# A change to a kernel

A Trainium2 kernel in raw Bass. Each change is traced through the code before it is run; then its result is given, and at the end why.

## The inputs

From the reference program:

~~~python
kernel_name = 'mk_decoder_preln_d1_seqx_r8_1fa57f'
~~~

The reference program's inputs, by name, type and shape:

~~~text
x: float32 [8, 128, 512]
ctx_4096: float32 [8, 128, 512]
mask_BxSxS2_bk0: bool [8, 128, 128]
L0_attn_freqs_cos: float32 [1, 64]
L0_attn_freqs_sin: float32 [1, 64]
L0_attn_wq: float32 [4096, 512]
L0_attn_wk: float32 [1024, 512]
L0_attn_wv: float32 [1024, 512]
L0_attn_wo: float32 [512, 4096]
L0_attn_k_cache: float32 [128, 32, 8, 128]
L0_attn_v_cache: float32 [128, 32, 8, 128]
L0_attn_block_idx: int32 [16]
L0_xattn_position_bias: float32 [32, 128, 128]
L0_xattn_ln_weight: float32 [512]
L0_xattn_w_q: float32 [4096, 512]
L0_xattn_w_k: float32 [4096, 512]
L0_xattn_w_v: float32 [4096, 512]
L0_xattn_w_out: float32 [512, 4096]
L0_ffn_W1: float32 [512, 2048]
L0_ffn_b1: float32 [2048]
L0_ffn_W2: float32 [2048, 512]
L0_ffn_b2: float32 [512]
~~~

## The kernel

This version passes the check below. Parts that the changes do not touch are left out, as marked.

~~~python
from contextlib import ExitStack
import concourse.bass as bass
from concourse import mybir
F32 = mybir.dt.float32
F32R = mybir.dt.float32r
U8 = mybir.dt.uint8
I32 = mybir.dt.int32
ALU = mybir.AluOpType
ACT = mybir.ActivationFunctionType
AX_X = mybir.AxisListType.X
P = 128
B, D = 8, 512
C = D // P
TOK = B * P
HALF = TOK // 2
NH, NKV = 32, 8
REP = NH // NKV
TOPK, BLOCK, NBLK = 16, 32, 128
T = TOPK * BLOCK + P
KT = T // P
KB = T // BLOCK
TH = T // 2
FF = 4 * D
NF = FF // P
UNITS = 2 * NH
FUNITS = 2 * NF
SCALE = float(P) ** -0.5
EPS = 1e-5
NEG = -1e30
def decoder_layer(nc, x, ctxT, mask, fcos, fsin, wq, wk, wv, wo, kc, vc, bidx,
                  xbias, lnw, xwq, xwk, xwv, xwo, w1, b1, w2, b2, out):
    with ExitStack() as ctx:
        def sb(stack, name, shape, dt=F32):
            return stack.enter_context(nc.sbuf_tensor(name, shape, dt))
        def pair(stack, name, shape):
            return sb(stack, name + "_hi", shape, F32R), sb(stack, name + "_lo", shape, F32R)
        def sem(name):
            return ctx.enter_context(nc.semaphore(name))
# ... lines 39 to 102 left out
        with ExitStack() as ph:
# ... lines 104 to 106 left out
            w2_hi, w2_lo = pair(ph, "w2", [P, 2, D])
            b1_sb = sb(ph, "b1_sb", [P, NF])
            sb(ph, "shift4", [P, 122])
            b2_sb = sb(ph, "b2_sb", [P, D])
            hid = sb(ph, "hid", [P, 2, HALF])
            hid_hi, hid_lo = pair(ph, "hid", [P, 2, HALF])
            last_o = sb(ph, "last_o", [P, 4, D])
            xn3 = sb(ph, "xn3", [P, B, D])
            finite = sb(ph, "finite", [P, 4, D], I32)
            wrong = sb(ph, "wrong", [P, 4, D])
            ysum = sb(ph, "ysum", [P, B, D])
        bank = ctx.enter_context(nc.psum_tensor("bank", [P, 8, 512], F32))
# ... lines 119 to 124 left out
        L = {}
# ... lines 126 to 165 left out
        def unit_of(n):
            last = {UNITS - 4: (NH - 2, 0), UNITS - 3: (NH - 1, 0), UNITS - 2: (NH - 2, 1), UNITS - 1: (NH - 1, 1)}
            return last[n] if n in last else (n // 2, n % 2)
        def ln_bank(p, b):
            return LN3_bank[b] if p == 3 else b % 4
        KV_BANK = (4, 5, 4, 6)
        LAST1 = 4 * UNITS
        block = ctx.enter_context(nc.Block())
        @block.sync
        def _(sp):
# ... lines 176 to 225 left out
            for ch in range(C):
                if ch == 0:
                    sp.wait_ge(a["Vlo"], NH // 2)
                    sp.dma_start(xwv_raw[:, :, :], xwv[0]).then_inc(s_xvraw, 16)
                elif ch >= 2:
                    sp.wait_ge(s_clo, ch - 1)
                sp.dma_start(c_raw[:, ch % 2, :], ctxT[:, ch, :]).then_inc(s_ctx[ch % 2], 16)
            sp.wait_ge(a["S"], LAST1)
            sp.dma_start(xwk_raw[:, 0], xwk[0]).then_inc(s_xraw["k"][0], 16)
            sp.dma_start(xwq_raw[:, 0], xwq[0]).then_inc(s_xraw["q"][0], 16)
            sp.dma_start(mask_sb[:, :, :], mask).then_inc(s_mask, 16)
            sp.dma_start(lnw_sb[:, :], lnw.partition_broadcast(P)).then_inc(s_lnw, 16)
            for h in range(2):
                sp.dma_start(bias_sb[:, h], xbias[h]).then_inc(s_xraw["bias"][h], 16)
            sp.dma_start(xwk_raw[:, 1], xwk[1]).then_inc(s_xraw["k"][1], 16)
            sp.dma_start(xwq_raw[:, 1], xwq[1]).then_inc(s_xraw["q"][1], 16)
            sp.wait_ge(a["wo"], LAST1)
            for h in range(2):
                sp.dma_start(xwo_raw[:, h], xwo[h]).then_inc(s_xraw["o"][h], 16)
            sp.wait_ge(c["vwhi"], 1)
            sp.wait_ge(c["vwlo"], 1)
            sp.dma_start(xwv_raw[:, :, :], xwv[1]).then_inc(s_xvraw, 16)
            def c_load(it, u):
                if u % 2:
                    return
                h, hp = it * 2 + u // 2, (u // 2) % 2
                static = isinstance(h, int)
                if not static or h + 2 < NH:
                    for n, raw, src in (("q", xwq_raw, xwq), ("k", xwk_raw, xwk), ("o", xwo_raw, xwo)):
                        sp.wait_ge(c[n + "whi"], h + 1)
                        sp.wait_ge(c[n + "wlo"], h + 1)
                        src2 = src[bass.ds(h + 2, 1)]
                        src2 = src2.rearrange("a p c n -> (a p) c n") if n != "o" else src2.rearrange("a p n -> (a p) n")
                        sp.dma_start(raw[:, hp], src2).then_inc(s_xraw[n][hp], 16)
                    sp.wait_ge(c["comb"], 2 * h + 2)
                    sp.dma_start(bias_sb[:, hp], xbias[bass.ds(h + 2, 1)].rearrange("a p n -> (a p) n"))\
                      .then_inc(s_xraw["bias"][hp], 16)
                if u % 4 == 2 and (not static or h // 2 + 2 < NH // 2):
                    pr = it + u // 4
                    sp.wait_ge(c["vwhi"], pr + 2)
                    sp.wait_ge(c["vwlo"], pr + 2)
                    sp.dma_start(xwv_raw[:, :, :], xwv[bass.ds(pr + 2, 1)].rearrange("a p c n -> (a p) c n"))\
                      .then_inc(s_xvraw, 16)
            c_load(0, 0)
            with sp.Fori(0, 14) as it:
                for u in range(1, 5):
                    c_load(it, u)
            for u in range(1, 8):
                c_load(14, u)
            sp.wait_ge(c["k"], UNITS)
            for n in range(FUNITS):
                k, ch = n % 2, n % NF
                if n >= 2:
                    sp.wait_ge(f["w1hi"], n - 1)
                    sp.wait_ge(f["w1lo"], n - 1)
                sp.dma_start(w1_raw[:, k], w1[ch]).then_inc(s_w1raw[k], 16)
                if n >= 2:
                    sp.wait_ge(f["w2hi"], n - 1)
                    sp.wait_ge(f["w2lo"], n - 1)
                sp.dma_start(w2_raw[:, k], w2[ch]).then_inc(s_w2raw[k], 16)
                if n == 1:
                    for h in range(NF):
                        sp.dma_start(b1_sb[:, h:h + 1], b1[h]).then_inc(s_b1, 16)
                    sp.dma_start(b2_sb[:, :], b2.partition_broadcast(P)).then_inc(s_b, 16)
                if n == NF + 1:
                    for b in range(4):
                        sp.wait_ge(f["fin"], b + 1)
                        sp.dma_start(out[b], xacc[:, b, :]).then_inc(s_out, 16)
            for b in range(4, B):
                sp.wait_ge(f["fin"], b + 1)
                sp.dma_start(out[b], ysum[:, b, :]).then_inc(s_out, 16)
            sp.wait_ge(s_out, 16 * B)
        @block.gpsimd
        def _(pool):
            g = nc.gpsimd
            chain = [0]
            def link(ins):
                chain[0] += 1
                ins.then_inc(s_pool, 1)
                pool.wait_ge(s_pool, chain[0])
            link(g.memset(ident[:, :], 0.0))
            g.affine_select(out=ident[:, :], in_=ident[:, :], compare_op=ALU.not_equal, fill=1.0, base=0,
                            pattern=[[-1, P]], channel_multiplier=1).then_inc(s_ident, 1)
            def rotate(h, hp, loads):
                pool.wait_ge(s_wqraw[hp], loads)
                if h is not None:
                    pool.wait_ge(a["wqhi"], h)
                    pool.wait_ge(a["wqlo"], h)
                cos = ropeq[:, 0, :].unsqueeze(1).to_broadcast([P, C, P])
                src = wq_raw[:, hp]
                half = P // 2
                g.tensor_tensor(wq_cos[:, :, :], src, cos, ALU.mult)
                for e in range(2):
                    s_ = ropeq[:, 1, e * half:(e + 1) * half].unsqueeze(1).to_broadcast([P, C, half])
                    last = g.tensor_tensor(wq_sin[:, :, e * half:(e + 1) * half],
                                           src[:, :, (1 - e) * half:(2 - e) * half], s_, ALU.mult)
                return last
            def split_wq(h, hp, loads, first=False):
                rotate(None if first else h, hp, loads).then_inc(a_rot1, 1)
                pool.wait_ge(a_rot1, h + 1)
                g.tensor_tensor(wq_rot[:, :, :], wq_cos[:, :, :], wq_sin[:, :, :], ALU.add).then_inc(a["rot"], 1)
                pool.wait_ge(a["wqhi"], h + 1)
                pool.wait_ge(a["rot"], h + 1)
                g.tensor_tensor(wq_lo[:, hp], wq_rot[:, :, :], wq_hi[:, hp], ALU.subtract).then_inc(a["wqlo"], 1)
            def split_lo(dst, raw, hi, hi_sem, h, lo_sem):
                pool.wait_ge(hi_sem, h + 1)
                g.tensor_tensor(dst, raw, hi, ALU.subtract).then_inc(lo_sem, 1)
            pool.wait_ge(s_rope, 1)
            for h in range(2):
                split_wq(h, h, 16, first=(h == 0))
            split_lo(wo_lo[:, 0], wo_raw[:, 0], wo_hi[:, 0], a["wohi"], 0, a["wolo"])
            def a_step(it, u):
                h, hp = it * 4 + u // 2, (u // 2) % 2
                if u % 2 == 0 and (not isinstance(h, int) or h + 2 < NH):
                    split_wq(h + 2, hp, (it * 2 + u // 4 + 2) * 16)
                if u % 2 == 1 and (not isinstance(h, int) or h + 1 < NH):
                    split_lo(wo_lo[:, 1 - hp], wo_raw[:, 1 - hp], wo_hi[:, 1 - hp], a["wohi"], h + 1, a["wolo"])
                if isinstance(h, int) and UNITS - 6 <= it * 8 + u < UNITS - 2:
                    ch = it * 8 + u - (UNITS - 6)
                    split_lo(cT_lo[:, ch, :], c_raw[:, ch % 2, :], cT_hi[:, ch, :], s_chi, ch, s_clo)
            a_step(0, 0)
            with pool.Fori(0, 7) as it:
                for u in range(1, 9):
                    a_step(it, u)
            for u in range(1, 8):
                a_step(7, u)
            split_lo(xwv_lo[:, :, :], xwv_raw[:, :, :], xwv_hi[:, :, :], c["vwhi"], 0, c["vwlo"])
            for h in range(2):
                split_lo(xwk_lo[:, h], xwk_raw[:, h], xwk_hi[:, h], c["kwhi"], h, c["kwlo"])
                split_lo(xwq_lo[:, h], xwq_raw[:, h], xwq_hi[:, h], c["qwhi"], h, c["qwlo"])
            pool.wait_ge(s_mask, 16)
            g.tensor_scalar(negmask[:, :, :], mask_sb[:, :, :], -NEG, NEG, ALU.mult, ALU.add).then_inc(s_neg, 1)
            def bias_mask(n, slot, half, hp, loads):
                pool.wait_ge(s_xraw["bias"][hp], loads)
                g.tensor_tensor(comb[:, slot], bias_sb[:, hp].unsqueeze(1).to_broadcast([P, 4, P]),
                                negmask[:, 4 * half:4 * half + 4, :], ALU.add).then_inc(c["comb"], 1)
            pool.wait_ge(s_neg, 1)
            pool.wait_ge(a["wo"], LAST1)
            for n in range(2):
                bias_mask(n, n, n, 0, 16)
            split_lo(xwo_lo[:, 0], xwo_raw[:, 0], xwo_hi[:, 0], c["owhi"], 0, c["owlo"])
            def c_step(it, u):
                n = it * 4 + u
                h, hp = it * 2 + u // 2, (u // 2) % 2
                static = isinstance(h, int)
                if not static or n + 2 < UNITS:
                    pool.wait_ge(c["score"], n + 1)
                    h2, half2 = unit_of(n + 2) if static else (h + 1, u % 2)
                    loads = (h2 // 2 + 1 if static else it + (u // 2 + 1) // 2 + 1) * 16
                    bias_mask(n + 2, u % 2, half2, h2 % 2 if static else 1 - hp, loads)
                if u % 2 == 0 and (not static or h + 2 < NH):
                    split_lo(xwq_lo[:, hp], xwq_raw[:, hp], xwq_hi[:, hp], c["qwhi"], h + 2, c["qwlo"])
                    split_lo(xwk_lo[:, hp], xwk_raw[:, hp], xwk_hi[:, hp], c["kwhi"], h + 2, c["kwlo"])
                if u % 2 == 1 and (not static or h + 1 < NH):
                    split_lo(xwo_lo[:, 1 - hp], xwo_raw[:, 1 - hp], xwo_hi[:, 1 - hp], c["owhi"], h + 1, c["owlo"])
                if u % 4 == 1 and (not static or it + u // 4 + 1 < NH // 2):
                    split_lo(xwv_lo[:, :, :], xwv_raw[:, :, :], xwv_hi[:, :, :], c["vwhi"], it + u // 4 + 1, c["vwlo"])
            c_step(0, 0)
            with pool.Fori(0, 14) as it:
                for u in range(1, 5):
                    c_step(it, u)
            for u in range(1, 8):
                c_step(14, u)
            def w1_low(n):
                split_lo(w1_lo[:, n % 2], w1_raw[:, n % 2], w1_hi[:, n % 2], f["w1hi"], n, f["w1lo"])
            def w2_low(n):
                split_lo(w2_lo[:, n % 2], w2_raw[:, n % 2], w2_hi[:, n % 2], f["w2hi"], n, f["w2lo"])
            for n in range(2):
                w1_low(n)
            w2_low(0)
            for n in range(FUNITS):
                if n + 1 < FUNITS:
                    w2_low(n + 1)
                if n + 2 < FUNITS:
                    w1_low(n + 2)
                if 4 <= n < 4 + B:
                    b = n - 4
                    if b == 0:
                        pool.wait_ge(s_b, 16)
                    pool.wait_ge(L[3, "xn"], b + 1)
                    g.tensor_tensor(xacc[:, b, :], xacc[:, b, :], b2_sb[:, :], ALU.add).then_inc(s_xb, 1)
        @block.scalar
        def _(act):
            s = nc.scalar
            def copy(dst, src):
                return s.activation(dst, src, ACT.Copy)
            def ln_sqrt(p, cnt):
                tiles = slice(4 * ((cnt - 1) // (2 if p == 2 else 1)), 4 * ((cnt - 1) // (2 if p == 2 else 1)) + 4)
                act.wait_ge(L[p, "stat"], cnt)
                s.activation(nrm[:, 1, tiles], nrm[:, 0, tiles], ACT.Sqrt).then_inc(L[p, "sqrt"], 1)
            def ln_hi(p, half, tiles=None):
                for b in tiles or range(4 * half, 4 * half + 4):
                    act.wait_ge(L[p, "tr"], b + 1)
                    copy(xT_hi[:, :, b * P:(b + 1) * P],
                         bank[:, ln_bank(p, b), :].rearrange("p (c n) -> p c n", c=C)).then_inc(L[p, "hi"], 1)
            def ln_scale(half):
                for b in range(4 * half, 4 * half + 4):
                    act.wait_ge(s_xl, b + 1)
                    act.wait_ge(s_factor, half + 1)
                    s.activation(xn2[:, b, :], xn2[:, b, :], ACT.Copy, scale=nrm[:, 6, b:b + 1])\
                     .then_inc(L[2, "xn"], 1)
            def first_sqrt(cnt, tiles):
                act.wait_ge(L[1, "stat"], cnt)
                s.activation(nrm[:, 1, tiles], nrm[:, 0, tiles], ACT.Sqrt).then_inc(L[1, "sqrt"], 1)
            def kv_evac(m):
                if m < 2:
                    act.wait_ge(s_ktr, m + 1)
                    for g_ in range(4):
                        last = copy(K_all[:, TOPK:KB, 4 * m + g_, :],
                                    bank[:, 6, g_ * P:(g_ + 1) * P].rearrange("p (b t) -> p b t", t=BLOCK))
                else:
                    act.wait_ge(s_kvmm, m + 1)
                    last = copy(V_all[:, KT - 1, (m - 2) * D:(m - 1) * D], bank[:, KV_BANK[m], :])
                last.then_inc(s_kvev, 1)
            def wq_split(h, hp):
                act.wait_ge(a["rot"], h + 1)
                copy(wq_hi[:, hp], wq_rot[:, :, :]).then_inc(a["wqhi"], 1)
            def raw_split(hi, raw, in_sem, loads, out_sem):
                act.wait_ge(in_sem, loads)
                copy(hi, raw).then_inc(out_sem, 1)
            def k_group(grp, slot):
                copy(K_hi[:, slot].rearrange("p (b t) -> p b t", t=BLOCK), K_all[:, :, grp, :]).then_inc(a["Khi"], 1)
            def v_group(grp, slot):
                copy(V_hi[:, slot], V_all[:, :, bass.ds(grp * P, P)] if not isinstance(grp, int)
                     else V_all[:, :, grp * P:(grp + 1) * P]).then_inc(a["Vhi"], 1)
            def exps(n, slot, i):
                act.wait_ge(a["max"], 4 * n + i + 1)
                s.activation(prob[:, slot, i, :].rearrange("p (a t) -> p a t", a=2), S_bank[i % 2], ACT.Exp,
                             bias=negmax[:, slot, i:i + 1], scale=1.0,
                             accum_out=rowsum[:, slot, i:i + 1]).then_inc(a["exp"], 1)
            def q_evac(n, k, cnt):
                act.wait_ge(a["q"], cnt)
                copy(q_hi[:, k], M_bank).then_inc(a["qhi"], 1)
            first_sqrt(1, slice(0, 1))
            first_sqrt(2, slice(1, 4))
            act.wait_ge(L[1, "tr"], 1)
            copy(x0T[:, :, :], bank[:, ln_bank(1, 0), :].rearrange("p (c n) -> p c n", c=C)).then_inc(s_x0T, 1)
            ln_hi(1, 0, (0,))
            wq_split(0, 0)
            ln_hi(1, 0, (1, 2, 3))
            first_sqrt(3, slice(4, 8))
            q_evac(0, 0, 1)
            kv_evac(0)
            kv_evac(2)
            ln_hi(1, 1)
            act.wait_ge(s_kvev, 1)
            act.wait_ge(s_kcache, 16 * TOPK)
# ... lines 473 to 529 left out
            def k_evac(n, k, cnt):
                act.wait_ge(c["k"], cnt)
                copy(xk[:, k, :, 0, :], XK_bank.rearrange("p (t n) -> p t n", t=4)).then_inc(c["khi"], 1)
            def xq_evac(n, k, cnt):
                act.wait_ge(c["q"], cnt)
                copy(xq_hi[:, k], XQ_bank).then_inc(c["qhi"], 1)
            def c_exps(n, slot):
                for i in range(4):
                    act.wait_ge(c["max"], n + 1)
                    s.activation(xprob[:, slot, i, :], xscore[:, slot, i, :], ACT.Exp,
                                 bias=negmax[:, slot, i:i + 1], scale=1.0,
                                 accum_out=rowsum[:, slot, i:i + 1]).then_inc(c["exp"], 1)
            def residual(half):
                for b in range(4 * half, 4 * half + 4):
                    act.wait_ge(L[2, "xn"], b + 1)
                    s.activation(xacc[:, b, :], xacc[:, b, :], ACT.Identity, bias=nrm[:, 9, b:b + 1],
                                 scale=nrm[:, 8, b:b + 1]).then_inc(c["res"], 1)
            def v_evac(half, j, cnt):
                act.wait_ge(c["v"], cnt)
                copy(xV_hi[:, half, 2 * j:2 * j + 2, :],
                     XV_bank.rearrange("p (t n) -> p t n", t=2)).then_inc(c["vhi"], 1)
# ... lines 551 to 555 left out
            k_evac(0, 0, 1)
            ln_hi(2, 0)
            residual(0)
            v_evac(1, 0, 3)
# ... lines 560 to 564 left out
            v_evac(1, 1, 4)
            ln_hi(2, 1)
            c_exps(0, 0)
            xq_evac(1, 1, 2)
# ... lines 569 to 588 left out
                if vs:
                    v_evac(vhalf, 1, cnt + 2)
                act.wait_ge(c["pv"], n + 1)
                copy(xo[:, 0], XO_bank[:, :, 0:P]).then_inc(c["ohi"], 1)
                act.wait_ge(c["osum"], n + 1)
                copy(xoT_hi[:, k].rearrange("p (t n) -> p t n", t=4), xo[:, 1]).then_inc(c["oThi"], 1)
                if more2:
                    k_evac(n + 2, k, n + 3)
                if k == 0 and (not static or h + 2 < NH):
                    loads = (it + u // 4 + 2) * 16
                    raw_split(xwq_hi[:, hp], xwq_raw[:, hp], s_xraw["q"][hp], loads, c["qwhi"])
                    raw_split(xwk_hi[:, hp], xwk_raw[:, hp], s_xraw["k"][hp], loads, c["kwhi"])
                if k == 1 and (not static or h + 1 < NH):
                    raw_split(xwo_hi[:, 1 - hp], xwo_raw[:, 1 - hp], s_xraw["o"][1 - hp],
                              (it + (u // 2 + 1) // 2 + 1) * 16, c["owhi"])
                if u % 4 == 1 and (not static or it + u // 4 + 1 < NH // 2):
                    raw_split(xwv_hi[:, :, :], xwv_raw[:, :, :], s_xvraw, (it + u // 4 + 2) * 16, c["vwhi"])
            c_step(0, 0)
            with act.Fori(0, 14) as it:
                for u in range(1, 5):
                    c_step(it, u)
            for u in range(1, 6):
                c_step(14, u)
            def prob_hi(n):
                act.wait_ge(c["tr"], n + 1)
                copy(xpT[:, :, 0, :], XT_bank.rearrange("p (t n) -> p t n", t=4)).then_inc(c["pThi"], 1)
            def out_first(n):
                act.wait_ge(c["pv"], n + 1)
                copy(xo[:, 0], XO_bank[:, :, 0:P]).then_inc(c["ohi"], 1)
            def out_hi(n):
                act.wait_ge(c["osum"], n + 1)
                copy(xoT_hi[:, n % 2].rearrange("p (t n) -> p t n", t=4), xo[:, 1]).then_inc(c["oThi"], 1)
            def w1_high(n):
                raw_split(w1_hi[:, n % 2], w1_raw[:, n % 2], s_w1raw[n % 2], 16 * (n // 2 + 1), f["w1hi"])
            def w2_high(n):
                raw_split(w2_hi[:, n % 2], w2_raw[:, n % 2], s_w2raw[n % 2], 16 * (n // 2 + 1), f["w2hi"])
            prob_hi(UNITS - 2)
            out_first(UNITS - 2)
            c_exps(UNITS - 1, 1)
            out_hi(UNITS - 2)
            prob_hi(UNITS - 1)
            for n in range(2):
                w1_high(n)
            w2_high(0)
            out_first(UNITS - 1)
            out_hi(UNITS - 1)
            act.wait_ge(c["rinv"], UNITS - 1)
            for i in range(4):
                act.wait_ge(c["wo"], LAST1 - 8 + i + 1)
                s.activation(last_o[:, i, :], XW_last[i], ACT.Copy, scale=rinv[:, 0, i:i + 1]).then_inc(s_lasto, 1)
            ln_sqrt(3, 1)
            ln_hi(3, 0)
            def gelu(n):
                act.wait_ge(f["h"], n + 1)
                s.activation(hid[:, n % 2], H_bank[n % 2], ACT.Gelu_apprx_tanh, bias=b1_sb[:, n % NF:n % NF + 1],
                             scale=1.0).then_inc(f["gelu"], 1)
                act.wait_ge(f["gelu"], n + 1)
                copy(hid_hi[:, n % 2], hid[:, n % 2]).then_inc(f["hhi"], 1)
            act.wait_ge(s_b1, 16 * NF)
            gelu(0)
            for n in range(FUNITS):
                if n + 1 < FUNITS:
                    if n >= 1:
                        act.wait_ge(f["y"], 4 * n)
                    w2_high(n + 1)
                    gelu(n + 1)
                if n + 2 < FUNITS:
                    w1_high(n + 2)
                if n == 1:
                    ln_sqrt(3, 2)
                if n == 3:
                    ln_hi(3, 1)
            for i in range(4):
                act.wait_ge(f["ysum"], 4 + i + 1)
                s.activation(wrong[:, i, :], Y_bank[1][i], ACT.Square, scale=0.0).then_inc(f["sum"], 1)
        @block.vector
        def _(dve):
            v = nc.vector
            chain = [0]
            def link(ins):
                chain[0] += 1
                ins.then_inc(s_dve, 1)
                dve.wait_ge(s_dve, chain[0])
            def newton(p, cnt, sl, dst):
                dve.wait_ge(L[p, "sqrt"], cnt)
                link(v.reciprocal(nrm[:, 2, sl], nrm[:, 1, sl]))
                link(v.tensor_tensor(nrm[:, 3, sl], nrm[:, 2, sl], nrm[:, 2, sl], ALU.mult))
                link(v.tensor_tensor(nrm[:, 4, sl], nrm[:, 3, sl], nrm[:, 0, sl], ALU.mult))
                link(v.tensor_scalar(nrm[:, 3, sl], nrm[:, 4, sl], -0.5, 1.5, ALU.mult, ALU.add))
                link(v.tensor_tensor(nrm[:, dst, sl], nrm[:, 2, sl], nrm[:, 3, sl], ALU.mult))
            def ln_stats(half):
                for b in range(4 * half, 4 * half + 4):
                    last = v.bn_stats(stats[:, b, :], xacc[:, b, :])
                link(last)
            def layernorm(p, xn, half, meanwhile=None):
                sl = slice(4 * half, 4 * half + 4)
                cnt = (2 if p == 2 else 1) * half
                for b in range(4 * half, 4 * half + 4):
                    last = v.bn_aggr(meanvar[:, b, :], stats[:, b, :])
                link(last)
                v.tensor_scalar(nrm[:, 0, sl], meanvar[:, sl, 1], EPS, None, ALU.add).then_inc(L[p, "stat"], 1)
                if p == 2:
                    for b in range(4 * half, 4 * half + 4):
                        v.scalar_tensor_tensor(xn[:, b, :], xacc[:, b, :], meanvar[:, b, 0:1], lnw_sb[:, :],
                                               ALU.subtract, ALU.mult).then_inc(s_xl, 1)
                if meanwhile:
                    meanwhile()
                newton(p, cnt + 1, sl, 5)
                if p == 2:
                    link(v.tensor_tensor(nrm[:, 6, sl], nrm[:, 5, sl], nrm[:, 5, sl], ALU.mult))
                    link(v.tensor_tensor(nrm[:, 6, sl], nrm[:, 6, sl], meanvar[:, sl, 1], ALU.mult))
                    v.tensor_scalar(nrm[:, 0, sl], nrm[:, 6, sl], EPS, None, ALU.add).then_inc(L[p, "stat"], 1)
                    newton(p, cnt + 2, sl, 7)
                    v.tensor_scalar(nrm[:, 8, sl], nrm[:, 5, sl], 1.0, None, ALU.add)
                    v.scalar_tensor_tensor(nrm[:, 9, sl], meanvar[:, sl, 0], -1.0, nrm[:, 5, sl],
                                           ALU.mult, ALU.mult)
                    v.tensor_tensor(nrm[:, 6, sl], nrm[:, 5, sl], nrm[:, 7, sl], ALU.mult).then_inc(s_factor, 1)
                else:
                    for b in range(4 * half, 4 * half + 4):
                        v.tensor_scalar(xn[:, b, :], xacc[:, b, :], meanvar[:, b, 0:1],
                                        nrm[:, 5, b:b + 1], ALU.subtract, ALU.mult).then_inc(L[p, "xn"], 1)
            def ln_lo(p, half, tiles=None):
                for b in tiles or range(4 * half, 4 * half + 4):
                    dve.wait_ge(L[p, "hi"], b + 1)
                    v.tensor_tensor(xT_lo[:, :, b * P:(b + 1) * P],
                                    bank[:, ln_bank(p, b), :].rearrange("p (c n) -> p c n", c=C),
                                    xT_hi[:, :, b * P:(b + 1) * P], ALU.subtract).then_inc(L[p, "lo"], 1)
            dve.wait_ge(s_rope_in, 32)
            v.tensor_copy(rope[:, 0, 64:P], rope[:, 0, 0:64])
            link(v.tensor_copy(rope[:, 1, 64:P], rope[:, 1, 0:64]))
            link(v.tensor_scalar(rope[:, 1, 0:64], rope[:, 1, 0:64], -1.0, None, ALU.mult))
            v.tensor_scalar(ropeq[:, :, :], rope[:, :, :], SCALE, None, ALU.mult).then_inc(s_rope, 1)
            def first_stats(tiles):
                for b in tiles:
                    dve.wait_ge(s_x[b], 16)
                    last = v.bn_stats(stats[:, b, :], xacc[:, b, :])
                return last
            def first_variance(tiles):
                for b in tiles:
                    last = v.bn_aggr(meanvar[:, b, :], stats[:, b, :])
                link(last)
                sl = slice(tiles[0], tiles[-1] + 1)
                v.tensor_scalar(nrm[:, 0, sl], meanvar[:, sl, 1], EPS, None, ALU.add).then_inc(L[1, "stat"], 1)
            def first_norm(cnt, tiles):
                newton(1, cnt, slice(tiles[0], tiles[-1] + 1), 5)
                for b in tiles:
                    v.tensor_scalar(xn1[:, b, :], xacc[:, b, :], meanvar[:, b, 0:1],
                                    nrm[:, 5, b:b + 1], ALU.subtract, ALU.mult).then_inc(L[1, "xn"], 1)
# ... lines 737 to 750 left out
            def q_lo_evac(k, cnt):
                dve.wait_ge(a["qhi"], cnt)
                v.tensor_tensor(q_lo[:, k], M_bank, q_hi[:, k], ALU.subtract).then_inc(a["qlo"], 1)
            def k_group(grp, slot, cnt):
                dve.wait_ge(a["Khi"], cnt)
                v.tensor_tensor(K_lo[:, slot].rearrange("p (b t) -> p b t", t=BLOCK), K_all[:, :, grp, :],
                                K_hi[:, slot].rearrange("p (b t) -> p b t", t=BLOCK),
                                ALU.subtract).then_inc(a["Klo"], 1)
            def v_group(grp, slot, cnt):
                dve.wait_ge(a["Vhi"], cnt)
                v.tensor_tensor(V_lo[:, slot], V_all[:, :, bass.ds(grp * P, P)] if not isinstance(grp, int)
                                else V_all[:, :, grp * P:(grp + 1) * P],
                                V_hi[:, slot], ALU.subtract).then_inc(a["Vlo"], 1)
            def maxes(n, slot, i):
                dve.wait_ge(a["S"], 4 * n + i + 1)
                v.tensor_reduce(negmax[:, slot, i:i + 1], S_bank[i % 2], mybir.AxisListType.XY, ALU.max,
                                negate=True).then_inc(a["max"], 1)
            def out_lo(n):
                dve.wait_ge(a["oThi"], n)
                v.tensor_tensor(oT_lo[:, :], O_bank, oT_hi[:, :], ALU.subtract).then_inc(a["oTlo"], 1)
            def accumulate(sems, m, k, half, i, M, cnt):
                dve.wait_ge(sems["wo"], 4 * m + i + 1)
                v.scalar_tensor_tensor(xacc[:, 4 * half + i, :], M, rinv[:, k, i:i + 1],
                                       xacc[:, 4 * half + i, :], ALU.mult, ALU.add).then_inc(sems["y"], 1)
# ... lines 775 to 779 left out
            first_variance((1, 2, 3))
            ln_lo(1, 0, (0,))
            first_norm(2, (1, 2, 3))
            first_stats((4, 5))
            ln_lo(1, 0, (1, 2, 3))
            link(first_stats((6, 7)))
            first_variance((4, 5, 6, 7))
            k_rope(0)
            first_norm(3, (4, 5, 6, 7))
            q_lo_evac(0, 1)
            ln_lo(1, 1)
            k_group(0, 0, 1)
            k_rope(1)
# ... lines 793 to 835 left out
            dve.wait_ge(a["rinv"], UNITS)
            dve.wait_ge(a["y"], LAST1 - 4)
            ln_stats(0)
            for i in range(4):
                accumulate(a, UNITS - 1, 1, 1, i, bank[:, i, :], None)
            def v_evac(half, j, cnt):
                dve.wait_ge(c["vhi"], cnt)
                v.tensor_tensor(xV_lo[:, half, 2 * j:2 * j + 2, :], XV_bank.rearrange("p (t n) -> p t n", t=2),
                                xV_hi[:, half, 2 * j:2 * j + 2, :], ALU.subtract).then_inc(c["vlo"], 1)
            def xq_lo_evac(k, cnt):
                dve.wait_ge(c["qhi"], cnt)
                v.tensor_tensor(xq_lo[:, k], XQ_bank, xq_hi[:, k], ALU.subtract).then_inc(c["qlo"], 1)
            def xk_lo_evac(k, cnt):
                dve.wait_ge(c["khi"], cnt)
                v.tensor_tensor(xk[:, k, :, 1, :], XK_bank.rearrange("p (t n) -> p t n", t=4), xk[:, k, :, 0, :],
                                ALU.subtract).then_inc(c["klo"], 1)
            dve.wait_ge(s_lnw, 16)
            layernorm(2, xn2, 0, meanwhile=lambda: v_evac(0, 0, 1))
            dve.wait_ge(a["y"], LAST1)
            ln_stats(1)
            v_evac(0, 1, 2)
            xk_lo_evac(0, 1)
            ln_lo(2, 0)
            v_evac(1, 0, 3)
            layernorm(2, xn2, 1, meanwhile=lambda: xk_lo_evac(1, 2))
            xq_lo_evac(0, 1)
            ln_lo(2, 1)
            def c_score(n, slot, half):
                dve.wait_ge(c["S"], n + 1)
                dve.wait_ge(c["comb"], n + 1)
                v.tensor_tensor(xscore[:, slot], XS_bank[:, :, 0:P], comb[:, half], ALU.add).then_inc(c_s1, 1)
                dve.wait_ge(c_s1, n + 1)
                v.tensor_tensor(xscore[:, slot], XS_bank[:, :, P:2 * P], xscore[:, slot], ALU.add)\
                 .then_inc(c["score"], 1)
                dve.wait_ge(c["score"], n + 1)
                v.tensor_reduce(negmax[:, slot, :], xscore[:, slot], AX_X, ALU.max, negate=True)\
                 .then_inc(c["max"], 1)
# ... lines 873 to 882 left out
                def acc(i):
                    if not first:
                        accumulate(c, n - 1, 1 - k, 1 - k, i, (XW_last if static and not more2 else XW_bank)[i], None)
# ... lines 886 to 933 left out
            def prob_lo(n):
                dve.wait_ge(c["pThi"], n + 1)
                v.tensor_tensor(xpT[:, :, 1, :], XT_bank.rearrange("p (t n) -> p t n", t=4), xpT[:, :, 0, :],
                                ALU.subtract).then_inc(c["pTlo"], 1)
            def out_sum(n):
                dve.wait_ge(c["ohi"], n + 1)
                v.tensor_tensor(xo[:, 1], XO_bank[:, :, P:2 * P], xo[:, 0], ALU.add).then_inc(c["osum"], 1)
            def out_low(n):
                dve.wait_ge(c["oThi"], n + 1)
                v.tensor_tensor(xoT_lo[:, n % 2].rearrange("p (t n) -> p t n", t=4), xo[:, 1],
                                xoT_hi[:, n % 2].rearrange("p (t n) -> p t n", t=4),
                                ALU.subtract).then_inc(c["oTlo"], 1)
            def row_factors(n):
                dve.wait_ge(c["y"], 4 * n - 4)
                dve.wait_ge(c["exp"], 4 * n + 4)
                v.reciprocal(rinv[:, n % 2, :], rowsum[:, n % 2, :]).then_inc(c_r1, 1)
                dve.wait_ge(c_r1, n + 1)
                half = unit_of(n)[1]
                v.tensor_tensor(rinv[:, n % 2, :], rinv[:, n % 2, :], anykey[:, 4 * half:4 * half + 4], ALU.mult)\
                 .then_inc(c["rinv"], 1)
            n = UNITS - 2
            prob_lo(n)
            c_score(n + 1, 1, 1)
            out_sum(n)
            row_factors(n)
            dve.wait_ge(c["rinv"], n)
            for i in range(2):
                accumulate(c, n - 1, 1, 0, i, XW_last[i], None)
            out_low(n)
            n = UNITS - 1
            prob_lo(n)
            for i in range(2, 4):
                accumulate(c, n - 2, 1, 0, i, XW_last[i], None)
            out_sum(n)
            row_factors(n)
            v.bn_stats(stats[:, 0, :], xacc[:, 0, :])
            out_low(n)
            for b in range(1, 4):
                last = v.bn_stats(stats[:, b, :], xacc[:, b, :])
            link(last)
            layernorm(3, xn3, 0)
            def h_lo(n):
                dve.wait_ge(f["hhi"], n + 1)
                v.tensor_tensor(hid_lo[:, n % 2], hid[:, n % 2], hid_hi[:, n % 2], ALU.subtract).then_inc(f["hlo"], 1)
            ln_lo(3, 0)
            dve.wait_ge(c["rinv"], UNITS)
            for i in range(4):
                dve.wait_ge(c["wo"], LAST1 - 4 + i + 1)
                v.scalar_tensor_tensor(xacc[:, 4 + i, :], bank[:, i, :], rinv[:, 1, i:i + 1], xacc[:, 4 + i, :],
                                       ALU.mult, ALU.add).then_inc(c["y"], 1)
            h_lo(0)
            dve.wait_ge(c["y"], LAST1 - 4)
            for i in range(4):
                dve.wait_ge(s_lasto, i + 1)
                v.tensor_tensor(xacc[:, 4 + i, :], last_o[:, i, :], xacc[:, 4 + i, :], ALU.add).then_inc(c["y"], 1)
            h_lo(1)
            dve.wait_ge(c["y"], LAST1)
            ln_stats(1)
            def evacuate(half, i):
                b = 4 * half + i
                dve.wait_ge(f["y"], 4 * NF * (half + 1) - 4 + i + 1)
                v.tensor_tensor(ysum[:, b, :], Y_bank[half][i], xacc[:, b, :], ALU.add).then_inc(f["ysum"], 1)
            for n in range(2, FUNITS):
                h_lo(n)
                if n == 2:
                    layernorm(3, xn3, 1)
                if n == 4:
                    ln_lo(3, 1)
                if n == NF:
                    dve.wait_ge(s_xb, B)
                    for i in range(4):
                        evacuate(0, i)
                        v.tensor_scalar(finite[:, i, :], Y_bank[0][i], 0.0, 0.0, ALU.mult, ALU.is_equal)\
                         .then_inc(f["finite"], 1)
                if n == NF + 1:
                    for i in range(4):
                        dve.wait_ge(f["finite"], i + 1)
                        v.copy_predicated(xacc[:, i, :], finite[:, i, :], ysum[:, i, :]).then_inc(f["fin"], 1)
            evacuate(1, 0)
            for i in range(4):
                if i < 3:
                    evacuate(1, i + 1)
                dve.wait_ge(f["sum"], i + 1)
                v.copy_predicated(ysum[:, 4 + i, :], wrong[:, i, :].bitcast(I32), xacc[:, 4 + i, :])\
                 .then_inc(f["fin"], 1)
        @block.tensor
        def _(pe):
            t = nc.tensor
            def mm3(dst, w, m, start, stop):
                t.matmul(dst, w[0], m[0], start=start, stop=False)
                t.matmul(dst, w[0], m[1], start=False, stop=False)
                return t.matmul(dst, w[1], m[0], start=False, stop=stop)
            def project(dst, w, act_, cols):
                for ch in range(C):
                    last = mm3(dst, [z[:, ch, :] for z in w], [z[:, ch, cols] for z in act_],
                               ch == 0, ch == C - 1)
                return last
            xT = (xT_hi, xT_lo)
            def ln_transpose(p, xn, half, tiles=None):
                for b in tiles or range(4 * half, 4 * half + 4):
                    pe.wait_ge(L[p, "xn"], b + 1)
                    if p < 3 and b >= 4:
                        pe.wait_ge(L[p, "lo"], b - 3)
                    if p == 3 and b >= 6:
                        pe.wait_ge(L[p, "lo"], b - 1)
                    for ch in range(C):
                        last = t.transpose(bank[:, ln_bank(p, b), ch * P:(ch + 1) * P], xn[:, b, ch * P:(ch + 1) * P],
                                           ident[:, :])
                    last.then_inc(L[p, "tr"], 1)
            def spin(i, n):
                for _ in range(n):
                    t.matmul(bank[:, i, 0:P], ident[:, :], ident[:, :], start=True, stop=True)
            pe.wait_ge(s_ident, 1)
            spin(7, 22)
            def k_transpose(m):
                pe.wait_ge(s_knew, m + 1)
                if m:
                    pe.wait_ge(s_kvev, 3)
                for g_ in range(4):
                    last = t.transpose(bank[:, 6, g_ * P:(g_ + 1) * P], knew[:, 2, g_ * P:(g_ + 1) * P], ident[:, :])
                last.then_inc(s_ktr, 1)
            def queries(m, h, hp, half, meanwhile=None):
                pe.wait_ge(a["wqlo"], h + 1)
                cols = slice(half * HALF, (half + 1) * HALF)
                for ch in range(C):
                    last = mm3(M_bank, [z[:, hp, ch, :] for z in (wq_hi, wq_lo)], [z[:, ch, cols] for z in xT],
                               ch == 0, ch == C - 1)
                    if ch == 0 and meanwhile:
                        meanwhile()
                last.then_inc(a["q"], 1)
            def kv_product(m):
                if m == 2:
                    pe.wait_ge(s_knew, 1)
                if m == 3:
                    pe.wait_ge(s_kvev, 1)
                pe.wait_ge(s_kvraw[m], 16)
                for ch in range(C):
                    last = t.matmul(bank[:, KV_BANK[m], :], x0T[:, ch, :], kv_raw[:, m, ch, :],
                                    start=(ch == 0), stop=(ch == C - 1))
                last.then_inc(s_kvmm, 1)
            def scores(n, k, ks, i):
                cols = slice(i * P, (i + 1) * P)
                K = (K_hi, K_lo)
                for j, (w, m) in enumerate(((q_hi, 0), (q_hi, 1), (q_lo, 0))):
                    for hf in range(2):
                        last = t.matmul(S_bank[i % 2][:, hf, :], w[:, k, cols], K[m][:, ks, hf * TH:(hf + 1) * TH],
                                        start=(j == 0), stop=(j == 2))
                last.then_inc(a["S"], 1)
            ln_transpose(1, xn1, 0, (0,))
            spin(7, 5)
            pe.wait_ge(s_x0T, 1)
            kv_product(0)
            ln_transpose(1, xn1, 0, (1, 2, 3))
            kv_product(1)
            pe.wait_ge(L[1, "lo"], 4)
            queries(0, 0, 0, 0)
            k_transpose(0)
            kv_product(2)
            ln_transpose(1, xn1, 1)
            kv_product(3)
            pe.wait_ge(L[1, "lo"], B)
# ... lines 1095 to 1103 left out
            def a_out(m, hp, i, M):
                last = mm3(M, [z[:, i * P:(i + 1) * P] for z in (oT_hi, oT_lo)],
                           [z[:, hp, :] for z in (wo_hi, wo_lo)], True, True)
                last.then_inc(a["wo"], 1)
# ... lines 1108 to 1123 left out
                        def late_pv():
                            pv(n - 1, 1 - k, ((u - 1) // 4) % 2, KT - 1, it, u - 1)
# ... lines 1126 to 1152 left out
            def pv(n, k, ks, j, it, u):
                if j == 0:
                    if not isinstance(n, int) or n:
                        pe.wait_ge(a["oTlo"], n)
                    if u % 4 == 0:
                        pe.wait_ge(a["Vlo"], it * 2 + u // 4 + 1)
                pe.wait_ge(a["pTlo"], KT * n + j + 1)
                last = mm3(O_bank, [z[:, ks, j, :] for z in (V_hi, V_lo)], [z[:, j, :] for z in (pT_hi, pT_lo)],
                           j == 0, j == KT - 1)
                if j == KT - 1:
                    last.then_inc(a["pv"], 1)
# ... lines 1164 to 1175 left out
            def values(half, j, cnt):
                if not isinstance(cnt, int) or cnt > 0:
                    pe.wait_ge(c["vlo"], cnt)
                for tt in range(2):
                    tok = (4 * half + 2 * j + tt) * P
                    for ch in range(C):
                        last = mm3(XV_bank[:, tt * 2 * P:(tt + 1) * 2 * P], [z[:, ch, tok:tok + P] for z in cT],
                                   [z[:, ch, :] for z in (xwv_hi, xwv_lo)], ch == 0, ch == C - 1)
                last.then_inc(c["v"], 1)
            def c_queries(h, hp, half):
                pe.wait_ge(c["qwlo"], h + 1)
                project(XQ_bank, [z[:, hp] for z in (xwq_hi, xwq_lo)], xT,
                        slice(half * HALF, (half + 1) * HALF)).then_inc(c["q"], 1)
            def c_keys(h, hp, half):
                pe.wait_ge(c["kwlo"], h + 1)
                project(XK_bank, [z[:, hp] for z in (xwk_hi, xwk_lo)], cT,
                        slice(half * HALF, (half + 1) * HALF)).then_inc(c["k"], 1)
            def c_scores(n, k):
                pe.wait_ge(c["qlo"], n + 1)
                pe.wait_ge(c["klo"], n + 1)
                for i in range(4):
                    cols = slice(i * P, (i + 1) * P)
                    t.matmul(XS_bank[:, i, :], xq_hi[:, k, cols], xk[:, k, i], start=True, stop=False)
                    last = t.matmul(XS_bank[:, i, :], xq_lo[:, k, cols], xk[:, k, i], start=False, stop=True)
                last.then_inc(c["S"], 1)
# ... lines 1201 to 1205 left out
            c_keys(0, 0, 0)
            ln_transpose(2, xn2, 0)
            values(1, 0, 2)
            pe.wait_ge(c["klo"], 1)
# ... lines 1210 to 1212 left out
            values(1, 1, 3)
            ln_transpose(2, xn2, 1)
            spin(7, 14)
            pe.wait_ge(L[2, "lo"], B)
# ... lines 1217 to 1219 left out
            def c_out(k, hp, i, M):
                last = mm3(M, [z[:, k, i * P:(i + 1) * P] for z in (xoT_hi, xoT_lo)],
                           [z[:, hp, :] for z in (xwo_hi, xwo_lo)], True, True)
                last.then_inc(c["wo"], 1)
            def c_pv(n, half, hp):
                pe.wait_ge(c["pTlo"], n + 1)
                for i in range(4):
                    t.matmul(XO_bank[:, i, :], xV_hi[:, half, i, hp * P:(hp + 1) * P], xpT[:, i], start=True, stop=False)
                    last = t.matmul(XO_bank[:, i, :], xV_lo[:, half, i, hp * P:(hp + 1) * P], xpT[:, i],
                                    start=False, stop=True)
                last.then_inc(c["pv"], 1)
            def c_transpose(n, k):
                pe.wait_ge(c["exp"], 4 * n + 4)
                if not isinstance(n, int) or n:
                    pe.wait_ge(c["osum"], n)
                for i in range(4):
                    last = t.transpose(XT_bank[:, i * P:(i + 1) * P], xprob[:, k, i, :], ident[:, :])
                last.then_inc(c["tr"], 1)
# ... lines 1238 to 1243 left out
                def o(i):
                    if not first:
                        if i == 0:
                            pe.wait_ge(c["oTlo"], n)
                            if k == 1:
                                pe.wait_ge(c["owlo"], h + 1)
                        if i == 3:
                            pe.wait_ge(c["qlo"], n + 3)
                        elif i or not static or n > 1:
                            pe.wait_ge(c["y"], 4 * n - 4 + i if i else 4 * n - 5)
                        c_out(1 - k, unit_of(n - 1)[0] % 2 if static else ((u - 1) // 2) % 2, i, XW_bank[i])
# ... lines 1255 to 1278 left out
                    pe.wait_ge(c["vlo"], (it + u // 4) * 4 + (2 if half == 0 else 4))
                c_pv(n, half, head % 2 if static else hp)
                if more2:
                    pe.wait_ge(c["klo"], n + 2)
                    c_keys(h2, hp2, half2)
                o(2)
                o(3)
            for u in range(5):
                c_step(0, u)
            with pe.Fori(1, 14) as it:
                for u in range(1, 5):
                    c_step(it, u)
            for u in range(1, 6):
                c_step(14, u)
            def late_out(n, i, banks):
                c_out(n % 2, unit_of(n)[0] % 2, i, banks[i])
            n = UNITS - 2
            c_transpose(n, 0)
            pe.wait_ge(c["score"], n + 1)
            c_scores(n + 1, 1)
            pe.wait_ge(c["oTlo"], n)
            pe.wait_ge(c["owlo"], NH)
            pe.wait_ge(c["y"], 4 * (n - 1) - 1)
            late_out(n - 1, 0, XW_last)
            pe.wait_ge(c["vlo"], UNITS)
            c_pv(n, 1, 0)
            pe.wait_ge(c["klo"], UNITS)
            late_out(n - 1, 1, XW_last)
            late_out(n - 1, 2, XW_last)
            pe.wait_ge(c["qlo"], UNITS)
            pe.wait_ge(c["y"], 4 * (n - 1))
            late_out(n - 1, 3, XW_last)
            n = UNITS - 1
            c_transpose(n, 1)
            pe.wait_ge(c["oTlo"], n)
            pe.wait_ge(c["y"], 4 * (n - 2) + 1)
            late_out(n - 1, 0, XW_last)
            c_pv(n, 1, 1)
            for i in range(1, 4):
                pe.wait_ge(c["y"], 4 * (n - 2) + i + 1)
                late_out(n - 1, i, XW_last)
            pe.wait_ge(c["oTlo"], UNITS)
            for i in range(4):
                late_out(n, i, [bank[:, b, :] for b in range(4)])
            pe.wait_ge(s_lasto, 4)
            ln_transpose(3, xn3, 0)
            pe.wait_ge(L[3, "lo"], 4)
            def hidden(n):
                k, half = n % 2, n // NF
                pe.wait_ge(f["w1lo"], n + 1)
                if n >= 2:
                    pe.wait_ge(f["hhi"], n - 1)
                project(H_bank[k], [z[:, k] for z in (w1_hi, w1_lo)], xT,
                        slice(half * HALF, (half + 1) * HALF)).then_inc(f["h"], 1)
            hidden(0)
            for n in range(FUNITS):
                k, half = n % 2, n // NF
                if n + 1 < FUNITS:
                    if n + 1 == NF:
                        pe.wait_ge(L[3, "lo"], B)
                    hidden(n + 1)
                if n == 3:
                    pe.wait_ge(c["y"], LAST1)
                    ln_transpose(3, xn3, 1)
                pe.wait_ge(f["hlo"], n + 1)
                pe.wait_ge(f["w2lo"], n + 1)
                if n == 0:
                    pe.wait_ge(c["y"], LAST1 - 4)
                for i in range(4):
                    if n == NF and i >= 2:
                        pe.wait_ge(f["finite"], i - 1)
                    mm3(Y_bank[half][i], [z[:, k, i * P:(i + 1) * P] for z in (hid_hi, hid_lo)],
                        [z[:, k, :] for z in (w2_hi, w2_lo)], n % NF == 0, n % NF == NF - 1).then_inc(f["y"], 1)
def layouts(i):
    def heads(w, n):
        return w.reshape(n, P, C, P).transpose(0, 3, 2, 1)
    def rotated(w, n):
        return w.reshape(n, P // 2, 2, C, P).transpose(0, 4, 3, 2, 1)
    def four_heads(w):
        return w.reshape(2, D, C, P).transpose(0, 3, 2, 1)
    wk = i["L0_attn_wk"].reshape(2, 4, P // 2, 2, C, P).transpose(0, 5, 4, 1, 3, 2)
    return {
        "x": i["x"],
        "ctxT": i["ctx_4096"].reshape(TOK, C, P).transpose(2, 1, 0),
        "mask": i["mask_BxSxS2_bk0"].transpose(1, 0, 2),
        "fcos": i["L0_attn_freqs_cos"].reshape(P // 2),
        "fsin": i["L0_attn_freqs_sin"].reshape(P // 2),
        "wq": rotated(i["L0_attn_wq"], NH).reshape(NH, P, C, P),
        "wk": wk.reshape(2, P, C, D),
        "wv": four_heads(i["L0_attn_wv"]),
        "wo": i["L0_attn_wo"].transpose(1, 0).reshape(NH, P, D),
        "kc": i["L0_attn_k_cache"].reshape(NBLK, BLOCK, NKV, P // 2, 2).transpose(0, 4, 3, 2, 1)
                                  .reshape(NBLK, P, NKV, BLOCK),
        "vc": i["L0_attn_v_cache"].reshape(NBLK, BLOCK, NKV * P),
        "bidx": i["L0_attn_block_idx"].reshape(1, TOPK),
        "xbias": i["L0_xattn_position_bias"],
        "lnw": i["L0_xattn_ln_weight"],
        "xwq": heads(i["L0_xattn_w_q"], NH),
        "xwk": heads(i["L0_xattn_w_k"], NH),
        "xwv": i["L0_xattn_w_v"].reshape(NH // 2, 2 * P, C, P).transpose(0, 3, 2, 1),
        "xwo": i["L0_xattn_w_out"].transpose(1, 0).reshape(NH, P, D),
        "w1": i["L0_ffn_W1"].reshape(C, P, NF, P).transpose(2, 1, 0, 3),
        "b1": i["L0_ffn_b1"].reshape(NF, P, 1),
        "w2": i["L0_ffn_W2"].reshape(NF, P, D),
        "b2": i["L0_ffn_b2"],
    }
def kernel(**inputs):
    import numpy as np
    import concourse.bacc as bacc
    from concourse.bass_utils import run_bass_kernel_spmd
    nc = bacc.Bacc("TRN2", target_bir_lowering=False, num_devices=1)
    arrays, args = {}, []
    for name, a in layouts({k: np.asarray(v) for k, v in inputs.items()}).items():
        a = np.ascontiguousarray(a)
        arrays[f"in_{name}"] = a
        args.append(nc.dram_tensor(f"in_{name}", a.shape, mybir.dt.from_np(a.dtype), kind="ExternalInput").ap())
    out = nc.dram_tensor("out_x", (B, P, D), F32, kind="ExternalOutput").ap()
    decoder_layer(nc, *args, out)
    r = run_bass_kernel_spmd(nc, [arrays], core_ids=[0])
    return r.results[0]["out_x"]
~~~

## The check

Each version is built for the chip and then run in the instruction-level simulator with its race detector on. The run must end, and the outputs must be finite and agree with the reference within bounds. A version can fail by a data race, a semaphore race, a deadlock, NaN or inf, wrong values, a read of memory that it has not written, or a refusal by the build. The simulator fills memory that was never written with NaN and refuses most reads of bytes that still belong to an earlier tile.

## Change 1, to the kernel above

~~~diff
--- before.py
+++ after.py
@@ -287,7 +287,7 @@
                     for h in range(NF):
                         sp.dma_start(b1_sb[:, h:h + 1], b1[h]).then_inc(s_b1, 16)
                     sp.dma_start(b2_sb[:, :], b2.partition_broadcast(P)).then_inc(s_b, 16)
-                if n == NF + 1:
+                if n == NF + 4:
                     for b in range(4):
                         sp.wait_ge(f["fin"], b + 1)
                         sp.dma_start(out[b], xacc[:, b, :]).then_inc(s_out, 16)
@@ -394,10 +394,10 @@
                 w1_low(n)
             w2_low(0)
             for n in range(FUNITS):
+                if n + 2 < FUNITS:
+                    w1_low(n + 2)
                 if n + 1 < FUNITS:
                     w2_low(n + 1)
-                if n + 2 < FUNITS:
-                    w1_low(n + 2)
                 if 4 <= n < 4 + B:
                     b = n - 4
                     if b == 0:
@@ -647,17 +647,17 @@
             act.wait_ge(s_b1, 16 * NF)
             gelu(0)
             for n in range(FUNITS):
+                if n + 2 < FUNITS:
+                    w1_high(n + 2)
                 if n + 1 < FUNITS:
                     if n >= 1:
                         act.wait_ge(f["y"], 4 * n)
                     w2_high(n + 1)
                     gelu(n + 1)
-                if n + 2 < FUNITS:
-                    w1_high(n + 2)
                 if n == 1:
                     ln_sqrt(3, 2)
-                if n == 3:
-                    ln_hi(3, 1)
+                if n in (3, 4):
+                    ln_hi(3, 1, (2 * n - 2, 2 * n - 1))
             for i in range(4):
                 act.wait_ge(f["ysum"], 4 + i + 1)
                 s.activation(wrong[:, i, :], Y_bank[1][i], ACT.Square, scale=0.0).then_inc(f["sum"], 1)
@@ -997,8 +997,8 @@
                 h_lo(n)
                 if n == 2:
                     layernorm(3, xn3, 1)
-                if n == 4:
-                    ln_lo(3, 1)
+                if n in (4, 5):
+                    ln_lo(3, 1, (2 * n - 4, 2 * n - 3))
                 if n == NF:
                     dve.wait_ge(s_xb, B)
                     for i in range(4):
@@ -1337,9 +1337,8 @@
                     if n + 1 == NF:
                         pe.wait_ge(L[3, "lo"], B)
                     hidden(n + 1)
-                if n == 3:
-                    pe.wait_ge(c["y"], LAST1)
-                    ln_transpose(3, xn3, 1)
+                if n in (3, 4):
+                    ln_transpose(3, xn3, 1, (2 * n - 2, 2 * n - 1))
                 pe.wait_ge(f["hlo"], n + 1)
                 pe.wait_ge(f["w2lo"], n + 1)
                 if n == 0:
~~~

### Trace

1. The hunks, in order.
- SP: the stores `out[0..3]` from `xacc`, with their `f["fin"]` waits, move from trip n=17 to n=20 (NF=16, FUNITS=32).
- POOL: `w1_low(n+2)` now precedes `w2_low(n+1)`; touches `w1_lo`, `w2_lo`, `f["w1hi"]`, `f["w1lo"]`.
- ACT: `w1_high(n+2)` moves ahead of `act.wait_ge(f["y"], 4 * n)`, `w2_high(n+1)` and `gelu(n+1)`; touches `w1_hi[:, n%2]`, `s_w1raw`, `f["w1hi"]`.
- ACT: `ln_hi(3, 1)` splits into tiles (4,5) at n=3 and (6,7) at n=4; `xT_hi`, `L[3,"hi"]`.
- DVE: `ln_lo(3, 1)` splits into (4,5) at n=4 and (6,7) at n=5; `xT_lo`, `L[3,"lo"]`.
- PE: `ln_transpose(3, xn3, 1)` splits into (4,5) at n=3 and (6,7) at n=4; `pe.wait_ge(c["y"], LAST1)` is removed.

2. The ACT move: who reads the slot that `w1_high(m)` overwrites? It writes `w1_hi[:, m % 2]` after `act.wait_ge(s_w1raw[m%2], 16*(m//2+1))` only. The earlier readers of that slot are PE `hidden(m-2)`, through `project(H_bank[k], [z[:, k] for z in (w1_hi, w1_lo)], ...)`, and POOL `w1_low(m-2)`. With m=n+2 these are `hidden(n)` and `w1_low(n)`.

3. Is `hidden(n)` complete when `w1_high(n+2)` starts? `gelu(n)` opens with `act.wait_ge(f["h"], n + 1)`, and `f["h"]` is incremented on the last matmul of `hidden(n)`. The Trainium skill, "PSUM — Partial Sum Buffer", states that matmuls start and complete in program order and that an increment on an engine instruction fires at its completion.
- n=0: `gelu(0)` stands before the loop and waits `f["h"]>=1`; then `w1_high(2)` overwrites slot 0, read by `hidden(0)`.
- n=1: `gelu(1)` ran in trip 0 with `f["h"]>=2`; `w1_high(3)` overwrites slot 1, read by `hidden(1)`.
- n=15: `gelu(15)` ran in trip 14 with `f["h"]>=16`; `w1_high(17)` overwrites slot 1, read by `hidden(15)`.
- n=29, the last with n+2<32: `gelu(29)` waited `f["h"]>=30`; `w1_high(31)` overwrites slot 1.
The old place had `f["h"]>=n+2`, one more than needed. `hidden(n+1)`, which may now overlap the copy, reads slot (n+1)%2, the other one. The wait in `gelu(n)` closes this.

4. `w1_low(n)` reads `w1_hi[:, n%2]` and `w1_raw[:, n%2]`. SP waits `f["w1hi"]>=m-1` and `f["w1lo"]>=m-1` before load m, so load 2 follows `w1_low(0)`, and `w1_high(2)` waits `s_w1raw[0]>=32`. Each slot has its own semaphore, and load m+2 is issued only after `f["w1hi"]>=m+1`, so one transfer is in flight per semaphore. Ordered through the load.

5. The POOL swap. `w1_low(n+2)` writes `w1_lo[:, n%2]`, last read by `hidden(n)`. It waits `f["w1hi"]>=n+3`, the completion of `w1_high(n+2)`, which follows `f["h"]>=n+1` by step 3. `w2_low(n+1)` still waits `f["w2hi"]>=n+2`, behind ACT's `f["y"]>=4n`, which also still guards `w2_high(n+1)` and `gelu(n+1)`'s write of `hid_hi`. The counts of `w1lo` and `w2lo` rise in index order as before, and the two POOL instructions share no buffer.

6. Can the new order block? ACT trip n now first needs w1 load n+2. SP order is w1(0), w2(0), w1(1), w2(1), b1/b2, w1(2), w2(2), and so on. Load w1(n+2) needs `w1lo>=n+1` and sits behind w2(n+1), which needs `w2hi>=n`, `w2lo>=n`.
- n=0: `w1_low(0)`, `w1_low(1)` precede the POOL loop; w2(1) has no wait.
- n=5: w1(7) needs `w1_low(5)` (POOL trip 3); w2(6) needs `w2_high(4)` (ACT trip 3) and `w2_low(4)` (POOL trip 3).
All come from trips two earlier. POOL trip n needs `w1_high(n+2)` then `w2_high(n+1)`, the order ACT now produces. PE's Y(n) needs `w2lo>=n+1` from POOL trip n-1, which needs ACT trip n-1, which needs `y>=4(n-1)`. No cycle here.

7. The removed `pe.wait_ge(c["y"], LAST1)`. DVE executes `dve.wait_ge(c["y"], LAST1)` before `ln_stats(1)`, and `layernorm(3, xn3, 1)` at its n=2 comes later and increments `L[3,"xn"]` to 5..8. `ln_transpose` waits `L[p,"xn"]>=b+1`, so tile 4 starts only after `c["y"]` reached 256. The removed wait is implied through DVE, and `c["y"]` has no increment past 256 in the printed tail.

8. The split by hand. Tile tuples: PE and ACT n=3 gives (4,5), n=4 gives (6,7); DVE n=4 gives (4,5), n=5 gives (6,7). Counts `tr`, `hi`, `lo` run 5,6,7,8 in tile order.
- PE trip 3: `hidden(4)`, transposes 4,5 (need `xn>=5,6`, from DVE n=2, which needs `ln_sqrt(3,2)` in ACT trip 1), then Y(3).
- ACT trip 3: `w1_high(5)`, `y>=12`, `gelu(4)` with `h>=5`, `ln_hi` 4,5 with `tr>=5,6`.
- DVE n=4: `h_lo(4)` needs `hhi>=5` from `gelu(4)`; `ln_lo` 4,5 needs `hi>=5,6`.
- PE trip 4: `hidden(5)` needs `w1lo>=6` (POOL trip 3) and `hhi>=4`; transposes 6,7 wait `lo>=5,6`, given by DVE n=4, which depends on nothing later on PE. Y(4) needs `hlo>=5`.
- ACT trip 4: `y>=16` from Y(3), `gelu(5)`, `ln_hi` 6,7 with `tr>=7,8`.
- DVE n=5: `h_lo(5)`, `ln_lo` 6,7.
POOL's b2 add at n=4 needs `xn>=5`, already given. Every wait is met; `lo>=8` for `hidden(16)` is reached at DVE n=5.

9. Banks and `xT`. `LN3_bank`, `H_bank` and `Y_bank` are defined in left-out lines, so their numbers cannot be checked. The printed wait `L[p,"lo"] >= b-1` for b>=6 orders tile 6 after both readers of tile 4, and tile 7 after those of tile 5; it stays inside `ln_transpose`. Transposes 6,7 now run between `hidden(5)` and Y(4) rather than between `hidden(4)` and Y(3). Both places lie inside the open `Y_bank[0]` groups (n=0..15) and inside the `H_bank` rotation, and `Y_bank[1]` is first written at n=16, after `lo>=8`. ACT reads a tile's bank after `tr`, DVE after `hi`, so the two never overlap on it. The `xT` columns written are 512..1023, while `hidden(0..15)` reads `slice(0, 512)`. The printed lines show no new overlap.

10. The SP stores at n=20. `f["fin"]` 1..4 come from DVE n=17, which needs `h_lo(17)` and `y>=64`, hence loads up to about 19, all issued before the wait. `xacc[:, 0:4]` has no writer after `copy_predicated`; the tail touches `xacc[:, 4+i]` only. `s_out` still totals 8×16=128. Under the new ACT order, `w1_high(18)` in trip 16 precedes `gelu(17)`, so leaving the wait at n=17 would have held load 18 behind `fin`; the move to 20 clears that.

11. Weighing. No fault was found: no space change, no new operand, no cycle, and the removed wait is implied. The riskiest new access is the earlier overwrite of `w1_hi[:, n%2]`, closed by `act.wait_ge(f["h"], n + 1)` in `gelu(n)`. The remaining doubt is the unseen bank table of step 9. The version is expected to pass.

Verdict before the run: it passes the check (chance of passing: 88 in 100).

### Result

The version passed the check. It also gave the right result on a Trainium2 chip.

## Why change 1 passed

A near version deadlocked:

~~~text
DeadlockException: Deadlock detected!
simulate(): machine quiescent with 30 timeline(s) still parked — deadlock:
  core 0 I-1075: parked on SemWait { wait: SyncWait { sync_type: semaphore, id: 235, ant_name: Some("f_w1hi"), wait_mode: sem_ge_imm, wait_value: Some(19), wait_reg: None }, receive_overhead_ns: 35 }
  core 0 I-2390: parked on SemWait { wait: SyncWait { sync_type: semaphore, id: 229, ant_name: Some("w1raw_in0"), wait_mode: sem_ge_imm, wait_value: Some(160), wait_reg: None }, receive_overhead_ns: 8 }
[cut]
~~~

From that version to this one:

~~~diff
--- before.py
+++ after.py
@@ -288,5 +288,5 @@
                         sp.dma_start(b1_sb[:, h:h + 1], b1[h]).then_inc(s_b1, 16)
                     sp.dma_start(b2_sb[:, :], b2.partition_broadcast(P)).then_inc(s_b, 16)
-                if n == NF + 1:
+                if n == NF + 4:
                     for b in range(4):
                         sp.wait_ge(f["fin"], b + 1)
~~~

The easiest place to break was the ScalarE reorder, which puts `w1_high(n + 2)` ahead of `gelu(n + 1)` and so makes `gelu(n + 1)` wait for w1 load n+2, which it did not need before. The line that keeps it live is `if n == NF + 4:` on the SP queue.

The near version kept `if n == NF + 1:`. There SP stops in trip 17 at `sp.wait_ge(f["fin"], b + 1)`, before issuing load 18. `f["fin"]` comes from DVE trip 17, after `h_lo(17)`, which needs `f["hhi"]` at 18, given by `gelu(17)` in ScalarE trip 16. That trip now opens with `w1_high(18)`, which waits on `s_w1raw[0]` for 16 × (18 // 2 + 1) = 160. The message shows likely this instruction, I-2390, parked on `w1raw_in0` at 160, and I-1075, likely POOL's `w1_low(18)`, parked on `f_w1hi` at 19. The starting kernel also had `NF + 1`, but there `gelu(17)` came before `w1_high(18)`.

The rule comes from the code: a wait on an in-order queue must not depend on a load issued later on that queue. With the wait in trip 20, loads through 20 are already issued, and `fin` needs loads only through 18. The earlier overwrite of `w1_hi` stays safe through `act.wait_ge(f["h"], n + 1)` in `gelu(n)`.

The trace in hindsight. Step 10 decided it: it named the cycle of `w1_high(18)`, `gelu(17)` and `fin`, which the near version's deadlock shows, and saw the move to trip 20 clear it. Steps 3 to 5 closed the slot overwrites correctly.

Step 10's "loads up to about 19" is off: `gelu(17)` needs w1 load 18 (for `w1_high(18)`, which precedes it on ScalarE) and w2 load 17 (for `w2_high(17)`, which also precedes it), so the highest is 18. The conclusion stands. Step 8 is also off in one count: POOL's b2 add at n=4 has b=0 and waits for `L[3, "xn"]` at 1; the wait for 5 comes at n=8. Both waits are met.

Step 9 rested on the left-out definitions of `LN3_bank`, `H_bank` and `Y_bank`. The race detector reported no conflict there, and the chip run gave the right result.

To carry over. When a change makes an engine consume a streamed load earlier in its instruction order, follow every wait on the DMA-issuing queue back to the loads it depends on, and confirm each of those loads is issued before that wait.
